# A change to a kernel

A Trainium2 kernel in raw Bass for eight cores. Each change is traced through the code before it is run; then its result is given, and at the end why.

## The inputs

From the reference program:

~~~python
kernel_name = 'mk_seq_postln_d1_jaxref_1024_168f1f'
def setup_inputs(seed: int = 0):
    np.random.seed(seed)
    _w = jnp.asarray
    def _L0_attn_setup():
        import jax, jax.numpy as jnp
        import numpy as np
        EMBED_DIM = 1024
        NUM_HEADS = 16
        HEAD_DIM = EMBED_DIM // NUM_HEADS
        def _kernel_exp(x):
            return jnp.exp(x - jnp.max(x, axis=-1, keepdims=True))
        key = jax.random.key(seed)
        ks = jax.random.split(key, 9)
        s = 1.0 / np.sqrt(EMBED_DIM)
        inp = {'x': jax.random.normal(ks[0], (4, 8192, EMBED_DIM), dtype=jnp.float32)}
        for i, name in enumerate(['q', 'k', 'v', 'o']):
            inp[f'W{name}'] = jax.random.uniform(ks[1 + 2 * i], (EMBED_DIM, EMBED_DIM), jnp.float32, -s, s)
            inp[f'b{name}'] = jax.random.uniform(ks[2 + 2 * i], (EMBED_DIM,), jnp.float32, -s, s)
        return inp
    _L0_attn_in = _L0_attn_setup()
    def _L0_ffn_setup():
        import jax, jax.numpy as jnp
        import numpy as np
        EPS = 1e-05
        def _quantize(W):
            gamma = jnp.mean(jnp.abs(W))
            return jnp.clip(jnp.round(W / (gamma + EPS)), -1.0, 1.0)
        key = jax.random.key(seed)
        k_x, k_w1, k_b1, k_w2, k_b2 = jax.random.split(key, 5)
        n_embd = 1024
        d_ff = 4 * n_embd
        B, S = (4, 4096)
        bound1 = 1.0 / np.sqrt(n_embd)
        bound2 = 1.0 / np.sqrt(d_ff)
        x = jax.random.normal(k_x, (B, S, n_embd), dtype=jnp.float32)
        W1 = jax.random.uniform(k_w1, (d_ff, n_embd), jnp.float32, -bound1, bound1)
        b1 = jax.random.uniform(k_b1, (d_ff,), jnp.float32, -bound1, bound1)
        W2 = jax.random.uniform(k_w2, (n_embd, d_ff), jnp.float32, -bound2, bound2)
        b2 = jax.random.uniform(k_b2, (n_embd,), jnp.float32, -bound2, bound2)
        return {'x': x, 'W1': W1, 'b1': b1, 'W2': W2, 'b2': b2}
    _L0_ffn_in = _L0_ffn_setup()
    _d = {
        "L0_attn_x": _L0_attn_in["x"],
        "L0_attn_Wq": _L0_attn_in["Wq"],
        "L0_attn_bq": _L0_attn_in["bq"],
        "L0_attn_Wk": _L0_attn_in["Wk"],
        "L0_attn_bk": _L0_attn_in["bk"],
        "L0_attn_Wv": _L0_attn_in["Wv"],
        "L0_attn_bv": _L0_attn_in["bv"],
        "L0_attn_Wo": _L0_attn_in["Wo"],
        "L0_attn_bo": _L0_attn_in["bo"],
        "L0_ffn_W1": _L0_ffn_in["W1"],
        "L0_ffn_b1": _L0_ffn_in["b1"],
        "L0_ffn_W2": _L0_ffn_in["W2"],
        "L0_ffn_b2": _L0_ffn_in["b2"],
    }
    _x0 = _d["L0_attn_x"]
    _d["L0_attn_x"] = jax.random.normal(jax.random.fold_in(jax.random.key(seed), 1), (16, 2048, 1024), dtype=_x0.dtype)
    del _x0
    return _d
~~~

## The kernel

This version passes the check below. Parts that the changes do not touch are left out, as marked.

~~~python
import numpy as np
import concourse.bass as bass
import concourse.mybir as mybir
from concourse.bass_utils import run_bass_kernel_spmd
from concourse.alu_op_type import AluOpType
F32 = mybir.dt.float32
BF16 = mybir.dt.bfloat16
F16 = mybir.dt.float16
F8 = mybir.dt.float8e4
AF = mybir.ActivationFunctionType
AX = mybir.AxisListType
OP = AluOpType
# ... lines 13 to 15 left out
D = 1024
H = 16
HD = 64
NP = 8
# ... lines 20 to 26 left out
NS = 8
# ... lines 28 to 40 left out
AT_X = AT_WV + 57344
AT_KV = AT_X + 31744
AT_RA = AT_KV + 8256
# ... lines 44 to 53 left out
NM = 16
def slab_uses():
    per = ([], [])
    for c in range(4):
        per[0].append(("wq", c))
        per[1].append(("wq", c))
    for k in range(NP):
        per[k % 2].append(("wo", k))
    for q in range(2 * NJ):
        per[q % 2].append(("q", q))
# ... lines 64 to 66 left out
def gams(m, slot):
# ... lines 68 to 72 left out
    if m >= NS:
# ... lines 74 to 76 left out
def w2_schedule():
    out, k = [], 0
    for P in range(NPAIR):
# ... lines 80 to 82 left out
        out.append(range(k, k + n))
# ... lines 84 to 87 left out
def build_program():
# ... lines 89 to 93 left out
    wvT = nc.dram_tensor("wvT", [NP, 128, D], F32, kind="ExternalInput").ap()
# ... lines 95 to 113 left out
    def stack(at, end, specs):
        got, open_ = {}, []
        if at:
            g = nc.sbuf_tensor(f"pad{at}_{specs[0][0]}", [128, at // 4], F32)
            g.__enter__()
            open_.append(g)
        size = at
        for name, shape, dt in specs:
            g = nc.sbuf_tensor(name, shape, dt)
            got[name] = g.__enter__()
            open_.append(g)
            size += -(-int(np.prod(shape[1:])) * {F32: 4, BF16: 2, F16: 2, F8: 1}[dt] // 32) * 32
        assert size <= end, (specs[0][0], size, end)
        for g in reversed(open_):
            g.__exit__(None, None, None)
        return got
    def two(m, name):
        return [m[name + "0"], m[name + "1"]]
    m = stack(AT_COM, AT_W, [("ident", [128, 128], F32), ("b1_c", [128, F4C], F32), ("db1", [128, NJ], F32),
# ... lines 133 to 136 left out
    m = stack(AT_X, AT_KV, [("xa0", [128, NP, 128], F32), ("xb0", [128, NP, 128], F32),
# ... lines 138 to 141 left out
    m = stack(AT_KV, AT_RA, [("kv0", [128, 8 * 129], F32), ("kv1", [128, 8 * 129], F32)])
# ... lines 143 to 149 left out
    wkT_ = stack(AT_W, AT_WV, [("wkT_", [128, 7, 2, 4, 512], BF16)])["wkT_"]
    wvT_ = stack(AT_WV, AT_X, [("wvT_", [128, 7, 2, 4, 512], BF16)])["wvT_"]
    wtmp = []
    m = stack(AT_WV, AT_X, [(f"wk{n}{h}", [128, 2, 512], F32) for h in (0, 1)
                            for n in ("q11", "q12", "q21", "q22", "t1", "t2")])
    for hf in range(2):
        wtmp.append({n: m[f"wk{n}{hf}"] for n in ("q11", "q12", "q21", "q22", "t1", "t2")})
    m = stack(AT_RA, SB_END, [("kk0", [128, D], F32), ("kk1", [128, D], F32),
                              ("vp0", [128, 8 * 129], F32), ("vp1", [128, 8 * 129], F32),
                              ("bk_r", [128, D], F32), ("u2k", [128, 512], F32), ("u3k", [128, 512], F32),
                              ("u2v", [128, 512], F32), ("u3v", [128, 512], F32),
                              ("nmk0", [128, H], F32), ("nmk1", [128, H], F32), ("absps", [128, 80], F32),
                              ("wsl0", [128, D], F32), ("wsl1", [128, D], F32), ("scr0", [128, D], F8),
                              ("qout0", [128, 8, 512], F8), ("wring", [128, 4, 2, 512], BF16),
                              ("wt1", [128, 512], F32), ("wt2", [128, 512], F32)])
    kk, vp, nmk, wsl = two(m, "kk"), two(m, "vp"), two(m, "nmk"), two(m, "wsl")
    bk_r, u2k, u3k, u2v, u3v, absps = (m[n] for n in ("bk_r", "u2k", "u3k", "u2v", "u3v", "absps"))
    scr0, wring, wt1, wt2 = (m[n] for n in ("scr0", "wring", "wt1", "wt2"))
    qout = [m["qout0"]]
# ... lines 169 to 175 stand in the diff
    bv_r = m["bv_r"]
    qout.append(m["qout1"])
    wqT_ = stack(AT_W, AT_WV, [("wqT_", [128, 7, 2, 4, 512], BF16)])["wqT_"]
    m = stack(AT_WV, AT_X, [("wo0", [128, 2, D], BF16), ("wo1", [128, 2, D], BF16),
                            ("qb0", [128, D], F32), ("qb1", [128, D], F32),
                            ("qs0", [128, D], F32), ("qs1", [128, D], F32),
                            ("mh", [128, NP, D], BF16), ("ml", [128, NP, D], BF16)])
    wo, qb, qs, mh, ml = two(m, "wo"), two(m, "qb"), two(m, "qs"), m["mh"], m["ml"]
    m = stack(AT_RA, SB_END, [("bq_r", [128, D], F32), ("ksrep", [128, D], F32),
                              ("u2q", [128, 512], F32), ("u3q", [128, 512], F32),
                              ("qTh0", [128, NP, 128], BF16), ("qTh1", [128, NP, 128], BF16),
                              ("qTl0", [128, NP, 128], BF16), ("qTl1", [128, NP, 128], BF16),
                              ("bo_r", [128, D], F32), ("xt0", [128, D], F32), ("xt1", [128, D], F32),
                              ("x10", [128, D], F32), ("x11", [128, D], F32),
                              ("x1T0", [128, NP, 128], F32), ("x1T1", [128, NP, 128], F32),
                              ("kvTh", [128, NP, 128], BF16), ("kvTl", [128, NP, 128], BF16),
                              ("junk", [128, D], BF16), ("nma0", [128, H], F32), ("nma1", [128, H], F32),
# ... lines 193 to 196 left out
    m = stack(AT_RA + 32768, SB_END, [(f"wox{i}", [128, 2, D], BF16) for i in range(4)])
# ... lines 198 to 200 left out
    m = stack(AT_W, AT_B1, [("xq0", [128, 4, 256], F32), ("xq1", [128, 4, 256], F32),
# ... lines 202 to 210 left out
    m = stack(AT_B1, AT_RB, [("w1s", [128, NJ, 7, 4, 128], F8),
                               ("u3p0", [128, 256], F32), ("u3p1", [128, 256], F32)])
    w1s, u3p = m["w1s"], two(m, "u3p")
    m = stack(AT_RB, SB_END, [(f"st{q}{b}", [128, 2, 4, 128], F32) for q in (11, 12, 21, 22) for b in (0, 1)] +
# ... lines 215 to 218 left out
    boph.append(m["boph1"])
    bopl.append(m["bopl1"])
# ... lines 221 to 223 left out
    m = stack(AT_W, AT_W + 61440, [("fA11", [128, NJ, 128], F32), ("fA21", [128, NJ, 128], F32),
# ... lines 225 to 230 left out
    m = stack(AT_B1, AT_B1 + 57344, [("w2b", [128, 5, NJ, 512], F8), ("fA12", [128, NJ, 128], F32),
                                     ("fS4", [128, NJ, 128], F32)])
    w2b, fA12, fS4 = m["w2b"], m["fA12"], m["fS4"]
    m = stack(AT_B1 + 57344, AT_RB, [("junk2", [128, D], BF16), ("lS3", [128, NJ, 128], F16),
                                       ("lnt2", [128, 16], F32)])
    junk2, lS3, lnt2 = m["junk2"], m["lS3"], m["lnt2"]
    m = stack(AT_RB, at_bop1, [("ra0", [128, D], F32), ("ra1", [128, D], F32),
# ... lines 238 to 241 left out
    fA22.append(m["fA221"])
    m = stack(at_bop1, at_vsl, [("lA22", [128, NJ, 128], F16), ("s1u0", [128, 512], F32), ("s1u1", [128, 512], F32),
# ... lines 244 to 247 left out
    w2a = stack(at_vsl, SB_END, [("w2a", [128, 2, NJ, 512], F8)])["w2a"]
# ... lines 249 to 251 left out
    def ps(name):
        g = nc.psum_tensor(name, [128, 512], F32)
        t = g.__enter__()
        held.append(g)
# ... lines 256 to 259 left out
    def mk(name):
        g = nc.semaphore(name)
        h = g.__enter__()
        held.append(g)
# ... lines 264 to 267 left out
    d_xa, d_xb, d_wkq, d_wvq, d_wsl = mks("d_xa", 2), mks("d_xb", 2), mks("d_wkq", 8), mks("d_wvq", 4), mks("d_wsl", 2)
# ... lines 269 to 286 left out
    v_wt, v_wlo, v_qwt, v_qwl, v_wol = mk("v_wt"), mk("v_wlo"), mk("v_qwt"), mk("v_qwl"), mk("v_wol")
# ... lines 288 to 290 left out
    v_km, v_qm, v_kva, v_kvb, v_ksr = (mk(f"v_{n}") for n in ("km", "qm", "kva", "kvb", "ksr"))
    v_kvt, v_ml, v_qd, v_qn, v_qTl = (mk(f"v_{n}") for n in ("kvt", "ml", "qd", "qn", "qTl"))
# ... lines 293 to 303 left out
    def slab_free(kind, k, b):
        n = uses[b].index((kind, k))
        if n == 0:
            return v_wlo, 28
        kind, k = uses[b][n - 1]
        return {"wq": (v_qwl, 7 * (k + 1)), "wo": (v_wol, k + 1), "q": (v_qt, k + 1)}[kind]
    def n_sum(p, j):
        return 2 * j + p + 1 if p < 2 else 8 + 4 * (p - 2) + j + 1
    def n_half(p, i):
        return 2 * i + p + 1 if p < 2 else 14 + 7 * (p - 2) + i + 1
# ... lines 314 to 319 left out
    def sync_program(e):
        def load_x(w):
            si, i = divmod(w % NM, NS)
            if w >= 2:
                e.wait_ge(t_x, 7 * (w - 1))
            for buf, sem, t in ((xa, d_xa, 2 * i), (xb, d_xb, 2 * i + 1)):
                e.dma_start(out=buf[w % 2][:], in_=xfm[si, :, :, t * 128:(t + 1) * 128].rearrange("c p t -> p c t")
                            ).then_inc(sem[w % 2], 16)
        def load_quarter(src, p, n, sem):
            rh, ch = int(n[1]) - 1, int(n[2]) - 1
            c = 4 * rh + 2 * (p % 2)
            e.dma_start(out=wtmp[p][n][:], in_=src[c:c + 2, :, 512 * ch:512 * ch + 512].rearrange("c p d -> p c d")
                        ).then_inc(sem, 16)
        def load_slab(kind, k, b, src):
            e.wait_ge(*slab_free(kind, k, b))
            e.dma_start(out=wsl[b][:], in_=src).then_inc(d_wsl[b], 16)
        def load_wq(i):
            e.wait_ge(t_k, 7 * (NM - 1) + i + 1)
            e.dma_start(out=wqT_[:, i, :, :, :], in_=wqd[i, :, :, :, :]).then_inc(d_wkq[i], 16)
        def load_wo(si, prs):
            for pr in prs:
                if si == 0 and pr < 6:
                    e.dma_start(out=wo_at(si, pr)[:], in_=wod[pr, :, :, :]).then_inc(d_wo6, 16)
                    continue
                e.wait_ge(t_m, 2 * (pr - 5) if si == 0 else (2 * (pr + 7) if pr < 2 else 16 + 2 * (pr - 1)))
                e.dma_start(out=wo_at(si, pr)[:], in_=wod[pr, :, :, :]).then_inc(d_wo[pr % 2], 16)
# ... lines 346 to 352 stand in the diff
            e.dma_start(out=gsl[g % 2][:], in_=slab_src(g)).then_inc(d_gsl[g % 2], 16)
        def load_xt(n, r):
            if n:
                e.wait_ge(v_o, 2 * (2 * (n - 1) + r) + 2)
            t = token_tile(n, r)
            e.dma_start(out=xt[r][:], in_=xtm[t // NT, t % NT, :, :]).then_inc(d_xt[r], 16)
        def load_ksrep(si):
            e.wait_ge(d_kso, 16 * (si + 1))
            if si:
                e.wait_ge(v_qd, 4 * NT)
            e.dma_start(out=ksrep[:], in_=ksum_hbm[si, :][None, :].broadcast_to([128, D])).then_inc(d_ksr, 16)
        def load_w1(j):
            e.dma_start(out=w1s[:, j, :, :, :].rearrange("p o c f -> p o (c f)"),
                        in_=w1t[j, :, :, :]).then_inc(d_w1[j // 4], 16)
        def load_quarters(g):
            for b in range(2):
                e.wait_ge(d_x1t[b], 16 * (2 * g + 2))
# ... lines 370 to 382 left out
            return hd[u // 2, q, u % 2, :, :, :]
        def load_w2op(i):
            e.dma_start(out=w2op(i), in_=w2t[i, :, :, :]).then_inc(d_w2[i // 2], 16)
        def load_rest(u):
            ta, tb = tiles(u)
            if u >= 2:
                e.wait_ge(d_oa[u % 2], 16 * (u // 2))
                e.wait_ge(d_ob[u % 2], 16 * (u // 2))
            e.dma_start(out=rb[u % 2][:], in_=x1bd[tb, :, :]).then_inc(d_rb[u % 2], 16)
            e.dma_start(out=ra[u % 2][:], in_=x1bd[ta, :, :]).then_inc(d_ra[u % 2], 16)
        for n in ("q11", "q12", "q22", "q21"):
            for p in range(2):
                load_quarter(wkT, p, n, d_wkq[4 * p + ("q11", "q12", "q21", "q22").index(n)])
            if n == "q11":
                load_x(0)
        e.dma_start(out=bk_r[:], in_=bkd[None, :].broadcast_to([128, D])).then_inc(d_bkvq, 16)
        e.dma_start(out=b1_c[:], in_=b1d[:, :]).then_inc(d_b1o2, 16)
# ... lines 400 to 412 stand in the diff
        for m in range(NM):
            if m >= 1:
                load_x(m + 1)
            if m == NS:
                load_slab("q", 0, 0, slab_src(0))
                load_slab("q", 1, 1, slab_src(NJ))
                for b in range(2):
                    e.wait_ge(d_wos[b], 16 * NP // 2)
                e.dma_start(out=bv_r[:], in_=bvd[None, :].broadcast_to([128, D])).then_inc(d_bkvq, 16)
                e.wait_ge(d_gam, 32)
                for k in range(3):
                    e.dma_start(out=absps[:, 66 + k:67 + k],
                                in_=gam_hbm[k, :][None, :].broadcast_to([128, 1])).then_inc(d_gamb, 16)
            if m >= NS:
                for q in range(4 * (m - NS) + 2, min(4 * (m - NS) + 6, 2 * NJ)):
                    load_slab("q", q, q % 2, slab_src(q // 2 + NJ * (q % 2)))
                continue
# ... lines 430 to 438 left out
                        load_slab("wo", k, k % 2, woT[k, :, :])
                for g in gams(m, slot):
                    load_gam(g + 2)
        for s in range(4):
            e.wait_ge(d_wqs[s], 16 * 7)
        for i in range(7):
            load_wq(i)
        load_x(NM + 1)
        e.wait_ge(t_kv, NM)
        e.dma_start(out=bq_r[:], in_=bqd[None, :].broadcast_to([128, D])).then_inc(d_bkvq, 16)
        load_ksrep(0)
        e.dma_start(out=bo_r[:], in_=bod[None, :].broadcast_to([128, D])).then_inc(d_b1o2, 16)
        e.wait_ge(v_kvb, 16)
        e.wait_ge(g_qc, 4 * NJ)
        for b in range(2):
            e.wait_ge(d_w1t[b], 16 * NJ // 2)
        load_wo(0, range(6))
# ... lines 456 to 463 stand in the diff
                load_wo(1, range(2, NP))
            if n:
                load_xt(n, 0)
                load_xt(n, 1)
            if n == NS - 1:
                load_ksrep(1)
            if n == 4:
                load_wo(1, range(2))
        load_quarters(0)
        e.wait_ge(t_qtr, 4 * NM)
        for j in range(4):
            load_w1(j)
        e.wait_ge(t_o, 2 * NM)
        for j in range(4, NJ):
            load_w1(j)
        for P in range(NPAIR):
            g, j = divmod(P, NJ)
# ... lines 481 to 530 left out
    def tensor_program(e):
        def product(w, i, wt, bank, adds, first=None):
            hi = x_hi(w, i)
            for c in range(4):
                if first is not None and c % 2 == 0:
                    e.wait_ge(v_wlo, n_half(first + c // 2, i))
# ... lines 537 to 557 left out
        def v_product(m, i):
            if i == 0 and m:
                e.wait_ge(s_v11, m)
                e.wait_ge(v_kva, 3 * m)
            elif i == 1 and m:
                e.wait_ge(v_ve, 5 * (m - 1) + 4)
            elif i == 3 and m:
                e.wait_ge(v_ve, 5 * m)
                if m == NS:
                    e.wait_ge(v_ksr, 1)
# ... lines 568 to 596 left out
            e.wait_ge(s_kexp, 2 * m + 2)
            e.wait_ge(v_ve, 5 * m + 5)
            e.wait_ge(s_v11, m + 1)
            for r in range(2):
                for pr in range(8):
                    off = (pr % 3) * 129
                    last = e.matmul(PB[4 + pr // 3][:, off:off + 129], kk[r][:, pr * 128:(pr + 1) * 128],
                                    vp[r][:, pr * 129:(pr + 1) * 129], start=(r == 0 and pr % 3 == 0),
                                    stop=(r == 1 and (pr % 3 == 2 or pr == 7)))
            last.then_inc(t_kv, 1)
        def k_sums(si):
            e.wait_ge(v_kva, 24 * (si + 1))
            e.wait_ge(v_ve, 40 * (si + 1))
            if si == 0:
                e.wait_ge(v_gfin, 3)
                e.wait_ge(v_bmx, 2)
            e.transpose(p7[0:8, 0:128], kvacc[si][:].rearrange("p (a b) -> p a b", b=129)[:, :, 128],
                        ident[:]).then_inc(t_kst, 1)
# ... lines 615 to 621 stand in the diff
                for k in range(4):
                    pr = 4 * rr + k
                    last = e.transpose(banks[rr][:, k * 128:(k + 1) * 128],
                                       kvacc[si][:, pr * 129:pr * 129 + 128], ident[:])
                last.then_inc(t_kvt, 1)
        def merged(si):
            e.wait_ge(v_kvt, 2 * si + 2)
            if si:
                e.wait_ge(s_x1T, 4 * NS)
            for k in range(16):
                pr, hf = divmod(k, 2)
                n = 16 * si + k
                if k >= 4:
                    e.wait_ge(v_ml, n - 3)
                if si == 0 and k == 0:
                    e.wait_ge(d_wo6, 16 * 6)
                if hf == 0 and si == 0 and pr >= 6:
                    e.wait_ge(d_wo[pr % 2], 16)
                if hf == 0 and si == 1:
                    e.wait_ge(d_wo[pr % 2], 16 * (pr // 2 + 2))
                bank = mbank[k % 4]
                cols = slice(hf * 512, hf * 512 + 512)
                e.matmul(bank[:, :], kvTh[:, pr, :], wo_at(si, pr)[:, 0, cols], start=True, stop=False)
                e.matmul(bank[:, :], kvTh[:, pr, :], wo_at(si, pr)[:, 1, cols], start=False, stop=False)
                e.matmul(bank[:, :], kvTl[:, pr, :], wo_at(si, pr)[:, 0, cols], start=False, stop=True).then_inc(t_m, 1)
# ... lines 647 to 654 stand in the diff
                for rr in range(2):
                    for k in range(4):
                        c = 4 * rr + k
                        last = e.transpose(PB[4 + 2 * r + rr][:, k * 128:(k + 1) * 128],
                                           qs[r][:, c * 128:(c + 1) * 128], ident[:])
                    last.then_inc(t_qtr, 1)
        def o_proj(n, r):
            si = n // NS
            e.wait_ge(v_qTl, 4 * n + 2 * r + 2)
            if 1 <= n <= NM - 2:
                e.wait_ge(s_x1T, 4 * (n - 1) + 2 * r + 2)
            pa, pb, qh, ql = PB[4 + 2 * r], PB[5 + 2 * r], qTh[r], qTl[r]
            for c in range(NP):
                if n % NS == 0 and c in (0, NP - 1):
                    e.wait_ge(v_ml, 16 * si + (14 if c == 0 and r == 0 else 16))
                sp = c == NP - 1
                e.matmul(pa[:, :], qh[:, c, :], mh[:, c, 0:512], start=(c == 0), stop=False)
# ... lines 672 to 677 left out
        def x1_transposed(n, r, banks):
            e.wait_ge(s_ln1, 6 * (2 * n + r + 1))
            if n < NM - 2:
                e.wait_ge(v_qTl, 4 * (n + 1) + 2 * r + 2)
# ... lines 682 to 775 left out
        for m in range(NM):
            for i in range(7):
                k_product(m, i)
                if i == 2 and m:
                    kv(m - 1)
                if i == 3 and m == NS:
                    e.wait_ge(v_ve, 5 * NS)
                    e.wait_ge(v_gfin, 2)
                    e.wait_ge(g_con, 5)
                    e.transpose(p7[0:2, 0:128], absps[:, 64:66], ident[:]).then_inc(t_gam, 1)
                    e.wait_ge(v_bmx, 1)
                    e.transpose(p7[0:1, 128:256], absps[:, 72:73], ident[:]).then_inc(t_gam, 1)
                if i == 4 and m == NS:
                    k_sums(0)
            for i in range(7):
                v_product(m, i)
        for n in range(NM):
            for i in range(7):
                q_product(n, i)
# ... lines 795 to 801 stand in the diff
                        k_sums(1)
                    elif n >= 2:
                        x1_transposed(n - 2, 0, (p4, p5))
                elif i == 5:
                    if n == 1:
                        kv_transposed(0, (p6, p7))
                    elif n >= 2:
# ... lines 809 to 814 stand in the diff
            if n:
                o_proj(n - 1, 0)
                o_proj(n - 1, 1)
        x1_transposed(NM - 2, 0, (p0, p1))
        q_transposed(NM - 1)
        o_proj(NM - 1, 0)
        x1_transposed(NM - 2, 1, (p2, p3))
        o_proj(NM - 1, 1)
        for P in range(NPAIR):
            if P in (2, 4):
                e.wait_ge(v_f, 5 * (P - 2) + 5)
                x1_transposed(NM - 1, P // 2 - 1, (p2, p3))
            ffn1(P)
        for u in range(NU):
            ffn2(u)
    def scalar_program(e):
        def w_hi(p, i):
            t = wtmp[p]
            n = ("q11", "t2", "q12", "t1", "q21", "t2", "q22")[i]
            if i in (0, 4, 6):
                q = ("q11", "q12", "q21", "q22").index(n)
                if p < 2:
                    e.wait_ge(d_wkq[4 * p + q], 16)
                else:
                    e.wait_ge(d_wvq[q], 16 * (p - 1))
            else:
                e.wait_ge(v_wt, n_sum(p, (0, 1, 2, 0, 0, 3, 0)[i]))
            if p == 2 and i == 0:
                e.wait_ge(v_wlo, 14)
# ... lines 844 to 880 left out
        def kv_hi(si):
            e.wait_ge(t_m, 16) if si else None
            banks = (p2, p3) if si else (p6, p7)
            for rr in range(2):
                e.wait_ge(t_kvt, 2 * si + rr + 1)
                e.activation(kvTh[:, 4 * rr:4 * rr + 4, :].rearrange("p a b -> p (a b)"), banks[rr][:, :],
                             AF.Identity).then_inc(s_kvt, 1)
        def m_hi(si):
            if si:
                e.wait_ge(t_o, 2 * NS)
            for k in range(16):
                pr, hf = divmod(k, 2)
                e.wait_ge(t_m, 16 * si + k + 1)
                e.activation(mh[:, pr, hf * 512:hf * 512 + 512], mbank[k % 4][:, :], AF.Identity).then_inc(s_mh, 1)
# ... lines 895 to 907 left out
        def v_c11(m):
            e.wait_ge(t_x, 7 * m + 5)
            if m:
                e.wait_ge(t_kv, m)
            e.activation(vp[1][:].rearrange("p (a b) -> p a b", b=129)[:, 0:4, 0:128],
                         p4[:, :].rearrange("p (a b) -> p a b", b=128), AF.Identity).then_inc(s_v11, 1)
# ... lines 914 to 1008 left out
            e.activation(junk2[:], rb[b][:], AF.Square, scale=LN2_SQ, bias=lnt2[:, 5:6],
                         accum_out=lnt2[:, 7:8]).then_inc(s_ln2, 1)
            e.wait_ge(s_ln2, 8 * u + 3)
            e.activation(junk2[:], ra[b][:], AF.Square, scale=LN2_SQ, bias=lnt2[:, 4:5],
                         accum_out=lnt2[:, 6:7]).then_inc(s_ln2, 1)
            e.wait_ge(v_ln2, 4 * u + 3)
            e.activation(lnt2[:, 8:10], lnt2[:, 6:8], AF.Ln).then_inc(s_ln2, 1)
            e.wait_ge(s_ln2, 8 * u + 5)
            e.activation(lnt2[:, 10:12], lnt2[:, 8:10], AF.Exp, scale=-0.5).then_inc(s_ln2, 1)
            e.wait_ge(v_ln2, 4 * u + 4)
            e.activation(rb[b][:], rb[b][:], AF.Identity, bias=lnt2[:, 13:14], scale=lnt2[:, 11:12]).then_inc(s_ln2, 1)
            e.activation(ra[b][:], ra[b][:], AF.Identity, bias=lnt2[:, 12:13], scale=lnt2[:, 10:11]).then_inc(s_ln2, 1)
        for i in range(3):
            w_hi(0, i)
            w_hi(1, i)
        k_start(0)
        for i in range(3, 7):
            w_hi(0, i)
# ... lines 1027 to 1040 stand in the diff
            k_start(m)
            side(m, 1)
            side(m, 2)
            side(m, 3)
            k_exp(m, 0)
            v_start(m)
            k_exp(m, 1)
            side(m, 4)
            side(m, 5)
            side(m, 6)
            v_c11(m)
            side(m, 7)
        for n in range(NM):
            if n >= 2:
                ln1_sum(n - 2, 1)
# ... lines 1056 to 1075 stand in the diff
        ln1_sum(NM - 2, 1)
        x1_turned(NM - 2, 0)
        ln1_rest(NM - 2, 1)
        q_hi(NM - 1, 0)
        q_hi(NM - 1, 1)
        for i in range(4):
            x_operand_hi(0, i)
        x1_turned(NM - 2, 1)
        ln1_sum(NM - 1, 0)
        ln1_rest(NM - 1, 0)
        for i in range(4, 7):
            x_operand_hi(0, i)
        ln1_sum(NM - 1, 1)
        for P in range(NPAIR):
            g, j = divmod(P, NJ)
            if P in (2, 4):
                x1_turned(NM - 1, P // 2 - 1)
            f1_start(P)
# ... lines 1094 to 1110 left out
    def vector_program(e):
# ... lines 1112 to 1118 left out
        def x_sum(w, n):
            a11, a12 = xa[w % 2][:, 0:4, :], xa[w % 2][:, 4:8, :]
            a21, a22 = xb[w % 2][:, 0:4, :], xb[w % 2][:, 4:8, :]
            if w:
                e.wait_ge(t_x, 7 * (w - 1) + (0, 4, 2, 3, 7)[n])
            if n == 3:
                x_ready(w)
                e.tensor_tensor(xS3[:], a11, a21, op=OP.subtract).then_inc(v_xs, 1)
            elif n == 1:
                e.tensor_tensor(xS1[:], a21, a22, op=OP.add).then_inc(v_xs, 1)
            elif n == 2:
                e.wait_ge(v_xs, 4 * w + 2)
                e.tensor_tensor(xS2[:], xS1[:], a11, op=OP.subtract).then_inc(v_xs, 1)
            else:
                e.wait_ge(v_xs, 4 * w + 3)
                e.tensor_tensor(xS4[:], a12, xS2[:], op=OP.subtract).then_inc(v_xs, 1)
        def x_lo(w, i):
            if w:
                e.wait_ge(t_x, 7 * (w - 1) + i + 1)
            if i in (0, 4, 5):
                x_ready(w)
                src = xb[w % 2][:, 4:8, :] if i == 5 else xa[w % 2][:, i:i + 4, :]
            else:
                e.wait_ge(v_xs, 4 * w + {2: 1, 3: 2, 1: 3, 6: 4}[i])
                src = {2: xS3, 3: xS1, 1: xS2, 6: xS4}[i][:]
            e.tensor_tensor(xlo[:, i, :, :], src, x_hi(w, i), op=OP.subtract).then_inc(v_xl, 1)
        def x_late(w):
            x_lo(w, 5)
            x_sum(w, 4)
            x_lo(w, 6)
        def w_landed(p, n):
            q = ("q11", "q12", "q21", "q22").index(n)
            if p < 2:
                e.wait_ge(d_wkq[4 * p + q], 16)
            else:
                e.wait_ge(d_wvq[q], 16 * (p - 1))
        def w_sum(p, j):
            t = wtmp[p]
# ... lines 1157 to 1166 stand in the diff
            else:
                w_landed(p, "q21")
                e.wait_ge(v_wlo, n_half(p, 1))
                e.tensor_tensor(t["t2"][:], t["q21"][:], t["t2"][:], op=OP.subtract).then_inc(v_wt, 1)
        def w_lo(p, i):
            n = ("q11", "t2", "q12", "t1", "q21", "t2", "q22")[i]
            c = 2 * (p % 2)
            w = (wkT_, wvT_)[p // 2]
            e.wait_ge(s_wh, n_half(p, i))
# ... lines 1176 to 1192 stand in the diff
                e.wait_ge(*slab_full("wq", c, 0))
                e.tensor_tensor(wt1[:], b1[:, 512:1024], b1[:, 0:512], op=OP.subtract).then_inc(v_qwt, 1)
            elif j == 1:
                e.wait_ge(*slab_full("wq", c, 1))
                e.wait_ge(v_qwt, 4 * c + 1)
                e.tensor_tensor(wt2[:], b2[:, 512:1024], wt1[:], op=OP.subtract).then_inc(v_qwt, 1)
            elif j == 2:
                e.tensor_tensor(b1[:, 512:1024], b2[:, 512:1024], b1[:, 512:1024], op=OP.subtract).then_inc(v_qwt, 1)
            else:
                e.wait_ge(v_qwl, 7 * c + 2)
                e.tensor_tensor(wt2[:], b2[:, 0:512], wt2[:], op=OP.subtract).then_inc(v_qwt, 1)
        def wq_lo(c, i):
            n = 7 * c + i
            src = (wsl[0][:, 0:512], wt2[:], wsl[0][:, 512:1024], wt1[:], wsl[1][:, 0:512], wt2[:],
                   wsl[1][:, 512:1024])[i]
            e.wait_ge(s_qwh, n + 1)
            e.tensor_tensor(wring[:, n % 4, 1, :], src, wring[:, n % 4, 0, :], op=OP.subtract).then_inc(v_qwl, 1)
# ... lines 1210 to 1286 left out
        def side(m, slot):
# ... lines 1288 to 1308 left out
            q = 4 * (m - NS)
            if m == NS and slot >= 4:
                q1_lt(q + slot - 4)
                q1_tern(q + slot - 4)
            elif m > NS and slot % 2 == 0:
                q1_lt(q + slot // 2)
            elif m > NS:
# ... lines 1316 to 1338 left out
        def k_c12(m):
            e.wait_ge(t_k, 7 * m + 7)
            add(kk[1][:, 512:1024], p3[:, :], u2k[:]).then_inc(v_ke, 1)
# ... lines 1342 to 1356 left out
        def v_u2(m):
            e.wait_ge(t_x, 7 * m + 2)
            e.wait_ge(s_vs1, m + 1)
            add(u2v[:], p5[:, :], u2v[:]).then_inc(v_ve, 1)
        def v_u3(m):
            e.wait_ge(t_x, 7 * m + 3)
            e.wait_ge(v_ve, 5 * m + 1)
            add(u3v[:], p6[:, :], u2v[:]).then_inc(v_ve, 1)
        def v_c22(m):
            e.wait_ge(t_x, 7 * m + 4)
            e.wait_ge(v_ve, 5 * m + 2)
            if m == 0:
                e.wait_ge(g_con, 4)
            add(vh(0, 1), vq(p7), vq(u3v)).then_inc(v_ve, 1)
        def v_c21(m):
            e.wait_ge(t_x, 7 * m + 6)
            add(vh(0, 0), vq(p5), vq(u3v)).then_inc(v_ve, 1)
# ... lines 1374 to 1376 left out
        def kv_add(m):
            kva = kvacc[m // NS]
            e.wait_ge(t_kv, m + 1)
            for k, (bank, n) in enumerate(((p4, 387), (p5, 387), (p6, 258))):
                dst = kva[:, 387 * k:387 * k + n]
                if m % NS == 0:
                    e.tensor_copy(dst, bank[:, 0:n]).then_inc(v_kva, 1)
                else:
                    e.wait_ge(v_kva, 3 * (m - 1) + k + 1)
                    add(dst, bank[:, 0:n], dst).then_inc(v_kva, 1)
        def kv_bias(si):
            kva = kvacc[si]
            e.wait_ge(v_kva, 24 * (si + 1))
# ... lines 1390 to 1395 left out
        def ks_row(si):
# ... lines 1397 to 1399 left out
            e.tensor_copy(ksrow[:, :], p7[0:8, 0:128]).then_inc(v_ksr, 1)
# ... lines 1401 to 1408 left out
        def m_lo(si):
            for k in range(16):
                pr, hf = divmod(k, 2)
                cols = slice(hf * 512, hf * 512 + 512)
                e.wait_ge(s_mh, 16 * si + k + 1)
                e.scalar_tensor_tensor(ml[:, pr, cols], mbank[k % 4][:, :], 1.0, mh[:, pr, cols],
                                       op0=OP.mult, op1=OP.subtract).then_inc(v_ml, 1)
# ... lines 1416 to 1438 left out
        def q_bias(n, r):
            e.wait_ge(v_qe, 6 * n + (6 if r else 5))
            cols = slice(512 * r, 1024)
            e.tensor_tensor(qb[r][:, cols], qb[r][:, cols], bq_r[:, cols], op=OP.add).then_inc(v_qm, 1)
        def q_max(n, r):
            k = 2 * n + r
            e.wait_ge(v_qm, 3 * k + 1)
            e.tensor_reduce(one(nm[r]), heads(qb[r]), axis=AX.X, op=OP.max, negate=True).then_inc(v_qm, 1)
            e.wait_ge(v_qm, 3 * k + 2)
            if n:
                e.wait_ge(t_qtr, 4 * (n - 1) + 2 * r + 2)
            e.tensor_tensor(heads(qs[r]), heads(qb[r]), one(nm[r]).broadcast_to([128, H, HD]),
                            op=OP.add).then_inc(v_qm, 1)
        def q_norm(n, r):
            k = 2 * n + r
            e.wait_ge(s_qexp, k + 1)
            if n % NS == 0:
                e.wait_ge(d_ksr, 16 * (n // NS + 1))
# ... lines 1457 to 1466 left out
        def q_lo(n, r):
            for rr in range(2):
                e.wait_ge(s_qTh, 4 * n + 2 * r + rr + 1)
                e.scalar_tensor_tensor(qTl[r][:, 4 * rr:4 * rr + 4, :].rearrange("p a b -> p (a b)"),
                                       PB[4 + 2 * r + rr][:, :], 1.0,
                                       qTh[r][:, 4 * rr:4 * rr + 4, :].rearrange("p a b -> p (a b)"),
                                       op0=OP.mult, op1=OP.subtract).then_inc(v_qTl, 1)
# ... lines 1474 to 1625 left out
            e.wait_ge(t_u, 7 * u + 4)
            e.wait_ge(v_u, 9 * u + 4)
            e.scalar_tensor_tensor(rb[b][:, 512:1024], PB[4 * b + 3][:, :], hs[:, 0:1], rb[b][:, 512:1024],
                                   op0=OP.mult, op1=OP.add).then_inc(v_u, 1)
        def c21_out(u):
            b = u % 2
            e.wait_ge(t_u, 7 * u + 5)
            e.wait_ge(v_u, 9 * u + 5)
            e.scalar_tensor_tensor(rb[b][:, 0:512], PB[4 * b + 1][:, :], hs[:, 0:1], rb[b][:, 0:512],
                                   op0=OP.mult, op1=OP.add).then_inc(v_u, 1)
        def c11_out(u):
            b = u % 2
            e.wait_ge(t_u, 7 * u + 6)
            e.scalar_tensor_tensor(ra[b][:, 0:512], PB[4 * b][:, :], hs[:, 0:1], ra[b][:, 0:512],
                                   op0=OP.mult, op1=OP.add).then_inc(v_u, 1)
        def both(f, i):
            f(0, i)
# ... lines 1643 to 1659 stand in the diff
        x_lo(0, 5)
        both(w_sum, 3)
        x_sum(0, 4)
        x_lo(0, 6)
        k_u2(0)
        both(w_lo, 5)
        k_u3(0)
# ... lines 1667 to 1683 stand in the diff
                x_late(m)
                side(m, 0)
                k_u2(m)
                if m == NS:
                    gamma_sums()
                side(m, 1)
                k_u3(m)
                side(m, 2)
                k_c22(m)
                kv_add(m - 1)
                if m == NS:
                    gamma_ends()
                k_c11(m)
                side(m, 3)
                k_c21(m)
                k_bias(m, 0)
                k_max(m, 0)
                k_c12(m)
                k_bias(m, 1)
# ... lines 1703 to 1708 stand in the diff
                hidden_scale()
            side(m, 4)
            v_u2(m)
            x_sum(m + 1, 3)
            side(m, 5)
            v_u3(m)
            x_lo(m + 1, 2)
            x_sum(m + 1, 1)
            v_c22(m)
            x_sum(m + 1, 2)
            x_lo(m + 1, 1)
            x_lo(m + 1, 3)
            side(m, 6)
            x_lo(m + 1, 4)
            v_c21(m)
            side(m, 7)
            if m == NS:
                kv_bias(0)
        v_c12(NM - 1)
        x_late(NM)
        for n in range(NM):
            w = NM + n + 1
            more = n + 1 < NM
            if n >= 2:
                o_out(n - 2, 1)
            if more:
                x_lo(w, 0)
            if n >= 2:
                ln1_mean(n - 2, 1)
            q_u2(n)
            q_u3(n)
            if more:
                x_sum(w, 3)
                x_lo(w, 2)
# ... lines 1743 to 1754 stand in the diff
                x_sum(w, 1)
                x_sum(w, 2)
                x_lo(w, 1)
                x_lo(w, 3)
            q_c21(n)
            if n == 1:
                kv_lo(0)
            q_bias(n, 0)
            q_max(n, 0)
# ... lines 1764 to 1770 stand in the diff
                x_lo(w, 4)
                x_lo(w, 5)
            q_norm(n, 0)
            if more:
# ... lines 1775 to 1782 stand in the diff
        o_out(NM - 2, 1)
        ln1_mean(NM - 2, 1)
        q_lo(NM - 1, 0)
        q_lo(NM - 1, 1)
        for k in range(6):
            x_operand(0, k)
        o_out(NM - 1, 0)
        ln1_mean(NM - 1, 0)
        for k in range(6, 11):
            x_operand(0, k)
        o_out(NM - 1, 1)
        ln1_mean(NM - 1, 1)
        for P in range(NPAIR):
            g, j = divmod(P, NJ)
            f1_out(P)
            if g + 1 < NG and 2 <= j <= 12:
                x_operand(g + 1, j - 2)
# ... lines 1800 to 1851 left out
    def gpsimd_program(e):
# ... lines 1853 to 1865 left out
        def store_ksum(si):
            e.wait_ge(v_ksr, si + 1)
# ... lines 1868 to 2003 left out
def stage_inputs(L0_attn_x, L0_attn_Wq, L0_attn_bq, L0_attn_Wk, L0_attn_bk,
# ... lines 2005 to 2007 left out
    shared = {
        "wqT": np.ascontiguousarray(np.asarray(L0_attn_Wq).T).reshape(NP, 128, D),
        "wkT": np.ascontiguousarray(np.asarray(L0_attn_Wk).T).reshape(NP, 128, D),
        "wvT": np.ascontiguousarray(np.asarray(L0_attn_Wv).T).reshape(NP, 128, D),
# ... lines 2012 to 2025 left out
    for c in range(NCORES):
# ... lines 2027 to 2031 left out
        in_maps.append(m)
# ... lines 2033 to 2039 left out
~~~

## The check

Each version is built for the chip and then run in the instruction-level simulator with its race detector on. The run must end, and the outputs must be finite and agree with the reference within bounds. A version can fail by a data race, a semaphore race, a deadlock, NaN or inf, wrong values, a read of memory that it has not written, or a refusal by the build. The simulator fills memory that was never written with NaN and refuses most reads of bytes that still belong to an earlier tile.

## Change 1, to the kernel above

~~~diff
--- before.py
+++ after.py
@@ -169,7 +169,8 @@
     at_wsl = AT_RA + 8192 + 8256 + 4096 + 8192 + 128 + 320
     m = stack(at_wsl, SB_END, [(f"wv{n}", [128, 2, 512], F32) for n in ("q11", "q12", "q21", "q22", "t1", "t2")])
     wtmp.append({n: m[f"wv{n}"] for n in ("q11", "q12", "q21", "q22", "t1", "t2")})
-    wtmp.append(wtmp[2])
+    m = stack(AT_KV, AT_RA, [("wvq12b", [128, 2, 512], F32), ("wvq22b", [128, 2, 512], F32)])
+    wtmp.append({**wtmp[2], "q12": m["wvq12b"], "q22": m["wvq22b"]})
     gsl = [stack(AT_KV + 4128, AT_RA, [("gsl0", [128, D], F32)])["gsl0"],
            stack(at_wsl + 8192 + 1024, SB_END, [("gsl1", [128, D], F32)])["gsl1"]]
     m = stack(at_wsl + 8192 + 1024 + 4096, SB_END, [("bv_r", [128, D], F32), ("qout1", [128, 8, 512], F8)])
@@ -346,7 +347,7 @@
         def load_gam(g):
             if g >= NSLAB:
                 return
-            if g == 1:
+            if g == 0:
                 e.wait_ge(v_wlo, 28)
             elif g >= 2:
                 e.wait_ge(s_gam, g - 1)
@@ -400,13 +401,13 @@
         for n in ("q11", "q12", "q22", "q21"):
             load_quarter(wvT, 2, n, d_wvq[("q11", "q12", "q21", "q22").index(n)])
         load_x(1)
+        e.wait_ge(v_wt, n_sum(2, 1))
+        load_quarter(wvT, 3, "q12", d_wvq[1])
+        load_quarter(wvT, 3, "q22", d_wvq[3])
         e.wait_ge(v_wlo, n_half(2, 0))
-        e.wait_ge(v_wt, n_sum(2, 0))
         load_quarter(wvT, 3, "q11", d_wvq[0])
-        e.wait_ge(v_wlo, n_half(2, 2))
-        load_quarter(wvT, 3, "q12", d_wvq[1])
-        e.wait_ge(v_wlo, n_half(2, 6))
-        load_quarter(wvT, 3, "q22", d_wvq[3])
+        e.wait_ge(v_wlo, n_half(2, 4))
+        e.wait_ge(v_wt, n_sum(2, 3))
         load_quarter(wvT, 3, "q21", d_wvq[2])
         load_gam(0)
         load_gam(1)
@@ -456,8 +457,8 @@
         load_xt(0, 0)
         load_xt(0, 1)
         for n in range(NM):
-            if n and n + 1 < NM:
-                load_x(NM + n + 1)
+            if n + 2 < NM:
+                load_x(NM + n + 2)
             if n == 1:
                 load_wo(0, range(6, NP))
             if n == NS + 1:
@@ -615,7 +616,8 @@
         def kv_transposed(si, banks):
             e.wait_ge(g_kvz, 16 * (si + 1))
             if si == 0:
-                e.wait_ge(v_qTl, 4)
+                e.wait_ge(v_kva, 3 * NM)
+                e.wait_ge(v_ksr, 2)
             else:
                 e.wait_ge(v_qe, 12)
             for rr in range(2):
@@ -647,8 +649,7 @@
         def q_transposed(n):
             e.wait_ge(v_qn, 2 * n + 2)
             if n == 0:
-                e.wait_ge(v_kva, 3 * NM)
-                e.wait_ge(v_ksr, 2)
+                e.wait_ge(v_ml, 16)
             else:
                 e.wait_ge(v_o, 4 * n)
             for r in range(2):
@@ -795,7 +796,7 @@
                 if i == 2:
                     if n == 0:
                         kv(NM - 1)
-                    else:
+                    elif n >= 2:
                         q_transposed(n - 1)
                 elif i == 4:
                     if n == 0:
@@ -809,6 +810,7 @@
                         x1_transposed(n - 2, 1, (p6, p7))
             if n == 1:
                 merged(0)
+                q_transposed(0)
                 kv_transposed(1, (p2, p3))
             if n == NS + 1:
                 merged(1)
@@ -1027,14 +1029,14 @@
             w_hi(1, i)
         for i in range(7):
             w_hi(2, i)
-        for i in range(2):
+        for i in range(5):
             w_hi(3, i)
         v_start(0)
-        for i in range(2, 7):
+        for i in range(5, 7):
             w_hi(3, i)
+        v_c11(0)
         k_exp(0, 0)
         k_exp(0, 1)
-        v_c11(0)
         side(0, 7)
         for m in range(1, NM):
             side(m, 0)
@@ -1056,20 +1058,21 @@
             q_start(n)
             if n >= 2:
                 ln1_rest(n - 2, 1)
+            if n == 1:
+                kv_hi(0)
+                m_hi(0)
             if n:
                 q_hi(n - 1, 0)
                 q_hi(n - 1, 1)
+            if n == 1:
+                kv_hi(1)
             if n >= 2:
                 x1_turned(n - 2, 0)
                 x1_turned(n - 2, 1)
-            if n == 1:
-                kv_hi(0)
-                m_hi(0)
-                kv_hi(1)
+            if n == NS + 1:
+                m_hi(1)
             q_exp(n, 0)
             q_exp(n, 1)
-            if n == NS + 1:
-                m_hi(1)
             if n:
                 ln1_sum(n - 1, 0)
                 ln1_rest(n - 1, 0)
@@ -1157,10 +1160,14 @@
             if j == 0:
                 w_landed(p, "q11")
                 w_landed(p, "q12")
+                if p == 3:
+                    e.wait_ge(v_wlo, n_half(2, 3))
                 e.tensor_tensor(t["t1"][:], t["q12"][:], t["q11"][:], op=OP.subtract).then_inc(v_wt, 1)
             elif j == 1:
                 w_landed(p, "q22")
                 e.wait_ge(v_wt, n_sum(p, 0))
+                if p == 3:
+                    e.wait_ge(v_wlo, n_half(2, 5))
                 e.tensor_tensor(t["t2"][:], t["q22"][:], t["t1"][:], op=OP.subtract).then_inc(v_wt, 1)
             elif j == 2:
                 e.tensor_tensor(t["q12"][:], t["q22"][:], t["q12"][:], op=OP.subtract).then_inc(v_wt, 1)
@@ -1176,17 +1183,14 @@
             e.tensor_tensor(w[:, i, 1, c:c + 2, :], wtmp[p][n][:], w[:, i, 0, c:c + 2, :],
                             op=OP.subtract).then_inc(v_wlo, 1)
         def wv_pass(p):
-            w_lo(p, 0)
             w_sum(p, 0)
             w_sum(p, 1)
+            w_sum(p, 2)
+            w_lo(p, 0)
             w_lo(p, 1)
-            w_sum(p, 2)
-            w_lo(p, 2)
-            w_lo(p, 3)
-            w_lo(p, 4)
             w_sum(p, 3)
-            w_lo(p, 5)
-            w_lo(p, 6)
+            for i in range(2, 7):
+                w_lo(p, i)
         def wq_sum(c, j):
             b1, b2 = wsl
             if j == 0:
@@ -1643,17 +1647,17 @@
             f(1, i)
         both(w_lo, 0)
         x_lo(0, 0)
-        both(w_sum, 0)
-        both(w_sum, 1)
         x_sum(0, 3)
         x_lo(0, 2)
         x_sum(0, 1)
         x_sum(0, 2)
+        both(w_sum, 0)
+        both(w_sum, 1)
         x_lo(0, 1)
-        x_lo(0, 3)
         both(w_lo, 1)
         both(w_sum, 2)
         both(w_lo, 2)
+        x_lo(0, 3)
         both(w_lo, 3)
         x_lo(0, 4)
         both(w_lo, 4)
@@ -1667,17 +1671,29 @@
         both(w_lo, 6)
         k_c22(0)
         wv_pass(2)
+        wv_pass(3)
+        v_u2(0)
+        v_u3(0)
+        v_c22(0)
         k_c11(0)
         k_c21(0)
+        x_lo(1, 0)
+        x_sum(1, 3)
+        x_lo(1, 2)
+        x_sum(1, 1)
+        x_sum(1, 2)
+        x_lo(1, 1)
+        x_lo(1, 3)
+        k_c12(0)
         k_bias(0, 0)
         k_max(0, 0)
-        k_c12(0)
+        v_c21(0)
         k_bias(0, 1)
         k_max(0, 1)
+        x_lo(1, 4)
         e.wait_ge(d_b1o2, 16)
         e.tensor_reduce(absps[:, 72:73], b1_c[:], axis=AX.X, op=OP.max,
                         apply_absolute_value=True).then_inc(v_bmx, 1)
-        wv_pass(3)
         for m in range(NM):
             if m:
                 v_c12(m - 1)
@@ -1703,6 +1719,8 @@
                 k_max(m, 1)
                 if m == NS:
                     ks_row(0)
+            if m == 0:
+                continue
             x_lo(m + 1, 0)
             if m == NS:
                 thresholds()
@@ -1743,12 +1761,12 @@
             if n == 0:
                 kv_add(NM - 1)
                 kv_bias(1)
-            else:
+            elif n >= 2:
                 q_lo(n - 1, 0)
             q_c22(n)
-            if n:
+            if n >= 2:
                 q_lo(n - 1, 1)
-            else:
+            elif n == 0:
                 ks_row(1)
             q_c11(n)
             if more:
@@ -1764,7 +1782,11 @@
             q_c12(n)
             if n == 1:
                 m_lo(0)
+                q_lo(0, 0)
+                q_lo(0, 1)
                 kv_lo(1)
+            elif n == NS + 1:
+                m_lo(1)
             q_bias(n, 1)
             q_max(n, 1)
             if more:
@@ -1775,8 +1797,6 @@
                 x_sum(w, 4)
                 x_lo(w, 6)
             q_norm(n, 1)
-            if n == NS + 1:
-                m_lo(1)
             if n:
                 o_out(n - 1, 0)
                 ln1_mean(n - 1, 0)
~~~

### Trace

1. The hunks in order:
   - Layout: `wtmp[3]` takes `q12`/`q22` from `wvq12b`/`wvq22b` at AT_KV. `load_gam(0)` now holds the `v_wlo` 28 wait.
   - Sync: the p=3 quarter loads wait on `v_wt` 10, `v_wlo` 15, `v_wlo` 19 and `v_wt` 12. `load_x(NM+n+2)` moves one trip earlier.
   - Tensor: `kv_transposed(0)` waits on `v_kva`, `v_ksr`. `q_transposed(0)` waits on `v_ml` 16 and moves from n=1, i=2 to after `merged(0)`.
   - Scalar: `w_hi(3,·)`, `v_start(0)` and `v_c11(0)` are reordered. At n=1, `kv_hi(0)` and `m_hi(0)` go before `q_hi(0,·)`. `m_hi(1)` goes before `q_exp`.
   - Vector: `w_sum` gets p=3 waits, `wv_pass` is reordered, the m=0 work is hoisted and trip 0 ends in `continue`. `q_lo(0,·)` moves after `m_lo(0)`, and `m_lo(1)` moves up.

2. Layout at AT_KV. `wvq12b` covers bytes 0 to 4096 and `wvq22b` 4096 to 8192, inside the 8256 bytes of the region. They overlie kv0 (0 to 4128) and gsl0 (4128 to 8224). Can the gsl0 load hit `wvq22b` too early? `load_gam(0)` waits `v_wlo` 28. The 28th half is `w_lo(3,6)`, the last reader of `q22`, and it waits for `s_wh`, which covers the scalar read. kv0 is first written by `kv_add(0)` after `t_kv` 1, whose products need every half. Closed.

3. Quarter loads on shared semaphores. Could the second `q12`/`q22` load mix its counts with the first? It is issued after `v_wt` ≥ n_sum(2,1) = 8+0+1+1 = 10. `w_sum(2,0)` waited on q11 and q12, and `w_sum(2,1)` on q22, each at 16, so the first increments are complete. The scalar wait of 16 in `w_hi(2,6)` stays true. The q11 bytes are last read by `w_sum(2,0)` and `w_lo(2,0)` (`v_wlo` 15). The q21 bytes are read by `w_lo(2,4)` (19) and `w_sum(2,3)` (`v_wt` 12). All are waited on.

4. Shared `t1` and `t2`. `w_sum(3,0)` overwrites t1 after `v_wlo` n_half(2,3) = 18, and `w_sum(3,1)` overwrites t2 after n_half(2,5) = 20. Those halves wait for the scalar reads. The new `wv_pass` order issues sums 0,1,2,3 and halves 0 to 6, so both count formulas hold. `w_sum(p,3)` waits n_half(p,1), already issued. Closed.

5. Start-up cycle test. Scalar runs `w_hi(3,0..4)`, needing `v_wt` up to 15 and the q21 load, then `v_start(0)`, presumably on the first v product. That product needs n_half(3,0) = 22, which `w_lo(3,0)` gives after `w_hi(3,0)`. Vector reaches `v_u2(0)` only after `wv_pass(3)`, whose last halves need `w_hi(3,5..6)`, issued after `v_start(0)`. The chain moves forward on the printed lines. `v_c11(0)` waits `t_x` 5. The bank waits inside the omitted part of `v_product` are unseen.

6. Hoisted m=0 work. The `v_ve` order stays u2, u3, c22, c21. The operand-low order for w=1 stays 0,2,1,3,4, and the sums stay 3,1,2. `x_sum(1,3)` waits `t_x` 3, `x_sum(1,1)` waits 4 and `x_sum(1,2)` waits 2, all met by v products of m=0. The `continue` drops vector `side(0,4..7)`. Whether those slots hold work is on omitted lines, so no fault is counted.

7. `load_x` one trip earlier. At n=1, sync waits `t_x` 7·(NM+2), that is all of `q_product(1,·)`, before `load_wo(0, range(6,NP))`. `merged(0)` needs those slabs only after the seven q products of trip 1. Nothing printed makes those products need the slabs. The last load is n=13, w=NM+15, the same final window as before.

8. The move of `q_transposed(0)`. In the tensor stream `if i == 2` now reads `elif n >= 2`, so at n=1 nothing is transposed there. After the product loop of n=1 come `merged(0)` and then `q_transposed(0)`. The latter waits `e.wait_ge(v_ml, 16)`, and it alone increments `t_qtr`. Inside `merged(0)`, `if k >= 4: e.wait_ge(v_ml, n - 3)` asks `v_ml` ≥ 1 at k=4.

9. Who supplies `v_ml`? `m_lo(0)` on the vector engine. The order there in trip n=1 is `q_c21(1)`, `kv_lo(0)`, `q_bias(1,0)`, `q_max(1,0)`, then `q_c12(1)`, `m_lo(0)`, `q_lo(0,0)`, `q_lo(0,1)`. Does any item before `m_lo(0)` need the moved transposes? `q_max` holds `if n: e.wait_ge(t_qtr, 4 * (n - 1) + 2 * r + 2)` ahead of the write of `qs[r]`. With n=1, r=0 the value is 2. The diff leaves this line unchanged.

10. Following the wait. In trip n=0 the guard `if n` is false, so `q_max` does not wait, and `t_qtr` stays 0. In trip n=1 the vector engine stops in `q_max(1,0)` at `t_qtr` ≥ 2. It executes its stream in order (the Trainium skill's TensorE page calls that queue strict FIFO), so `m_lo(0)` never issues and `v_ml` stays 0. The tensor engine may pass k=0..3 of `merged(0)`, then stops at k=4 on `v_ml` ≥ 1. `q_transposed(0)` stands behind it in program order and separately demands `v_ml` 16. Before the change the transposes came at n=1, i=2, ahead of `merged(0)`, and gave `t_qtr` 4 in time.

11. Could another increment free either side? Only `q_transposed` bears `.then_inc(t_qtr, 1)`, and for n=0 it has one call. Only `m_lo` feeds `v_ml`, and its k=0 increment lies behind `q_max(1,0)`. Scalar can perform `kv_hi(0)` and the first four `m_hi(0)` copies, then waits `t_m` 5. It supplies neither semaphore. Sync cannot help either. The cycle is closed: `t_qtr` 2 needs `v_ml` 16, and `v_ml` needs `t_qtr` 2.

12. Remaining places. For n ≥ 2, `q_transposed(n-1)` stays at i=2, ahead of `merged(1)` at n=9, so `q_max(9,0)` would find `t_qtr` 34 given in that trip. The earlier `m_lo(1)` and `m_hi(1)` therefore show no such loop. `kv_hi(1)` follows `m_hi(0)` and its `t_m` 16 wait, so it sits behind the same stall.

13. Weighing. The buffer moves and quarter waits close by counts. The dropped side slots are unseen and only possible. The loop between `q_max(1,0)` and `merged(0)`/`q_transposed(0)` is met on every schedule in the second q trip, before any output of the o projection. The expected end is that vector, tensor and scalar all stand still and the run never finishes.

Verdict before the run: it deadlocks (chance of passing: 3 in 100).

### Result

The version deadlocked.

~~~text
DeadlockException: Deadlock detected!
simulate(): machine quiescent with 5 timeline(s) still parked — deadlock:
  Core 0: DVE waits for PE, PE waits for DVE.
  Core 0: DVE is stuck at I-22014 (EventSemaphore, just before kernel.py:1454): t_qtr (Sem192) is 0 and must be >= 2. PE I-4514 (Matmult, kernel.py:659) would add 1, but comes 55 instructions after I-4459, where PE is stuck; 63 more instructions would add to it.
  Core 0: PE is stuck at I-4459 (EventSemaphore, just before kernel.py:646): v_ml (Sem240) is 0 and must be >= 1. DVE I-22019 (TensorScalarPtr, kernel.py:1418) would add 1, but comes 5 instructions after I-22014, where DVE is stuck; 31 more instructions would add to it.
  Core 0: PL is stuck at I-30208 (EventSemaphore, just before kernel.py:1904): d_xt0 (Sem131) is 16 and must be >= 32. SP I-396 (DMACopy, kernel.py:359) would add 16, but comes 1 instruction after I-395, where SP is stuck; 14 more instructions would add to it.
  Core 0: SP is stuck at I-395 (EventSemaphore, just before kernel.py:359): v_o (Sem244) is 0 and must be >= 2. DVE I-22105 (TensorScalarPtr, kernel.py:1290) would add 1, but comes 91 instructions after I-22014, where DVE is stuck; 63 more instructions would add to it.
  Core 0: ACT is stuck at I-27371 (EventSemaphore, just before kernel.py:896): t_m (Sem191) is 4 and must be >= 5. PE I-4462 (Matmult, kernel.py:648) would add 1, but comes 3 instructions after I-4459, where PE is stuck; 27 more instructions would add to it.
~~~

## Trying a fix

Steps 9 to 11 of the trace found this fault: DVE's I-22014, `t_qtr` 0 of 2, is `q_max(1,0)`; PE's I-4459, `v_ml` 0 of 1, is k=4 of `merged(0)`. The stuck SP, PL and ACT lines follow from these two. Moving `q_max(1,0)` behind `m_lo(0)` keeps the moved transposes.

~~~diff
--- before.py
+++ after.py
@@ -1779,5 +1779,6 @@
                 kv_lo(0)
             q_bias(n, 0)
-            q_max(n, 0)
+            if n != 1:
+                q_max(n, 0)
             q_c12(n)
             if n == 1:
@@ -1785,4 +1786,5 @@
                 q_lo(0, 0)
                 q_lo(0, 1)
+                q_max(n, 0)
                 kv_lo(1)
             elif n == NS + 1:
~~~

At n=1 the vector engine reaches `m_lo(0)` without `t_qtr`, so `merged(0)` ends, `q_transposed(0)` gets `v_ml` 16, and `q_max(1,0)` follows `q_lo(0,1)`. The `v_qm` sequence 7, 8, 9, 10 is unchanged, and `q_exp(1,0)` already stands behind `m_hi(0)`. The remaining risk is a fault hidden by the stall: the moved `load_x`, the dropped `side(0,4..7)`, or an omitted wait. No printed line shows one, so passing is more likely than not. Chance of passing: 76 in 100.

The patched version passed the check.

The run confirms the cure: with `q_max(1, 0)` behind `m_lo(0)` and `q_lo(0, 1)`, every engine finishes and the outputs agree in the simulator; the patched version was not run on a chip. The moved transposes stay. Given up for trip n=1 is the maximum taken ahead of `q_c12(1)`: only the second half of `q_max` waits on `t_qtr`, so the `tensor_reduce` could have stayed. No hunk was tested alone.

## Why change 1 failed

The rule comes from the code: a wait may rest on another engine's increment only if that engine can reach it without an increment that stands behind the wait itself.

A chip would hang too (not run): the waits are real semaphores, and each engine reaches them in its own program order.

The trace in hindsight. The trace reached the real cause. Steps 8 to 11 decided it, and the message shows the same waits for `t_qtr` 2, `v_ml` 1 and `t_m` 5. Recounted: the message's 1 + 63 = 64 additions to `t_qtr` are 4 from each of the 16 calls of `q_transposed`, and its 1 + 31 = 32 additions to `v_ml` are the 16 of `m_lo(0)` and the 16 of `m_lo(1)`, which supports step 11.

Steps 5 and 6 left open the bank waits inside `v_product` and the dropped `side(0, 4..7)`, which stand on left-out lines. The patched version keeps both and passed, which settles them for the simulator only. The earlier `load_x` of step 7 and the `n == NS + 1` moves of step 12 also stand in the patched version. The trace named no second fault, and the run showed none.

To carry over. When a producer call is moved behind another block on one engine, list every wait on the other engines that counts its increments, and check for each that no increment which the moved call or the block ahead of it now needs, directly or through a further engine, stands behind that wait.
